# A change to a kernel

A Trainium2 kernel in raw Bass. Each change is traced through the code before it is run; then its result is given, and at the end why.

## The inputs

From the reference program:

~~~python
kernel_name = 'mk_xattn_ffn_d2_seqx_r8_8733a9'
~~~

The reference program's inputs, by name, type and shape:

~~~text
x: float32 [8, 128, 128]
ctx_1024: float32 [8, 128, 128]
L0_xattn_wqg: float32 [128]
L0_xattn_bqg: float32 [128]
L0_xattn_wkg: float32 [128]
L0_xattn_bkg: float32 [128]
L0_xattn_wvg: float32 [128]
L0_xattn_bvg: float32 [128]
L0_xattn_wql: float32 [128]
L0_xattn_bql: float32 [128]
L0_xattn_wkl: float32 [128]
L0_xattn_bkl: float32 [128]
L0_xattn_wvl: float32 [128]
L0_xattn_bvl: float32 [128]
L0_xattn_wp: float32 [128]
L0_xattn_bp: float32 [128]
L0_ffn_sim_matrix: float32 [128, 16]
L0_ffn_gates: float32 [16]
L0_ffn_q_proj: float32 [16, 128, 64]
L0_ffn_k_proj: float32 [16, 128, 64]
L0_ffn_v_proj: float32 [16, 128, 64]
L0_ffn_o_proj: float32 [16, 64, 128]
L1_xattn_Wk: float32 [128, 128]
L1_xattn_bk: float32 [128]
L1_xattn_Wq: float32 [128, 128]
L1_xattn_bq: float32 [128]
L1_xattn_Wc: float32 [128, 128]
L1_xattn_bc: float32 [128]
L1_ffn_Wg: float32 [128, 8]
L1_ffn_W1: float32 [8, 128, 176]
L1_ffn_W2: float32 [8, 128, 176]
L1_ffn_W3: float32 [8, 176, 128]
L1_ffn_Ws1: float32 [128, 352]
L1_ffn_Ws2: float32 [128, 352]
L1_ffn_Ws3: float32 [352, 128]
~~~

## The kernel

This version passes the check below. Parts that the changes do not touch are left out, as marked.

~~~python
import math
from contextlib import ExitStack
import concourse.bass as bass
from concourse import mybir
F32 = mybir.dt.float32
F32R = mybir.dt.float32r
BF16 = mybir.dt.bfloat16
I32 = mybir.dt.int32
U32 = mybir.dt.uint32
ALU = mybir.AluOpType
ACT = mybir.ActivationFunctionType
AX = mybir.AxisListType
NB = 8
T = 128
C = 128
H0, D0 = 4, 32
E0, HD = 16, 64
H1, D1 = 16, 8
E1, HID = 8, 176
HS = 2 * HID
HALF = NB // 2
EPS = 1e-5
NEG = -1e30
RUP = HS + E1 * HID
NSHARED = HS // 128
NROUTED = E1 * HID // 128
NCH = NSHARED + NROUTED + 1
S0_SCALE = C ** -0.5
A_SCALE = HD ** -0.5
S1_SCALE = D1 ** -0.5
Q3 = 4 * NB + 3
NU = 2 * NB
F4 = 56
W4 = 13
SLOT = 8
MIX_EARLY = (0, 0, 0, 0, 0, -8, 4, -4)
SCORE_EARLY = (88, 56, 12, 4, 4, 4, 4, 4)
ATT_EARLY = (0, 0, 0, 0, 0, 0, 0, 0)
FIRST_EARLY = 0
SECOND_EARLY = 0
LAST = SLOT * (F4 + 2 * NCH + 4)
ON_POOL = 2 * NCH - 2
BY_PE = 3
WQG, BQG, WQL, BQL, WVG, BVG, WVL, BVL, WP = range(9)
R_BP, R_BC, R_BK, R_BQ = range(4)
def bc(ap, axis, n):
    a = ap.unsqueeze(axis)
    shape = list(a.shape)
    shape[axis] = n
    return a.to_broadcast(shape)
def build(nc, x_d, ctx_d, ctxT_d, cols_d, rows_d, kv_d, wattn_d, wqkv_d, wo_d, wa_d, wb_d, wdn_d, wg_d, out_d):
    starts, ends = {}, {}
    with ExitStack() as ctx:
        def sb(name, shape, dt=F32):
            t = ctx.enter_context(nc.sbuf_tensor(name, shape, dt))
            ends[name] = nc.sbuf_base
            starts[name] = nc.sbuf_base - math.prod(shape[1:]) * mybir.dt.size(dt)
            return t
        def over(name, shape, dt, under, skip=0):
            at = starts[under] + skip
            assert at + math.prod(shape[1:]) * mybir.dt.size(dt) <= ends[under]
            return nc.alloc_sbuf_tensor_at(name, shape, dt, offset=at)
        def sem(name):
            return ctx.enter_context(nc.semaphore(name))
        xr = sb("xr", [T, NB, C])
        cx = sb("cx", [T, NB, C])
        cxT = sb("cxT", [C, NB * T])
        colsim = sb("colsim", [C, 9 + E0])
        cols, sim = colsim[:, 0:9], colsim[:, 9:9 + E0]
        rowv = sb("rowv", [128, 4 * C + E0])
        rows = rowv[:, 0:4 * C].rearrange("p (a c) -> p a c", c=C)
        gates = rowv[:, 4 * C:4 * C + E0]
        kv = sb("kv", [C, 4, D0])
        wattn = sb("wattn", [C, 3, C])
        wqkv = sb("wqkv", [C, E0, 3 * HD])
        wo = sb("wo", [2 * HD, E0 // 2, C])
        wa = sb("wa", [C, RUP])
        wb = sb("wb", [C, RUP])
        wdn = sb("wdn", [128, NCH, C])
        wg = sb("wg", [C, E1])
        ident = sb("ident", [128, 128])
        identb = sb("identb", [128, 128], BF16)
        ones = sb("ones", [128, 128])
        causal = sb("causal", [T, T])
        orderi = sb("orderi", [128, E0], I32)
        order = sb("order", [128, E0])
        wp2 = sb("wp2", [C, 1])
        part16 = sb("part16", [128, E0])
        part8 = sb("part8", [128, E1])
        identr = sb("identr", [128, 128], F32R)
        sel = sb("sel", [128, E0, 128], BF16)
        selw = sb("selw", [128, E1, HID], BF16)
        st = sb("st", [128, 4, NB, 6])
        mv = sb("mv", [128, 4, NB, 2])
        ve = sb("ve", [128, 4, NB])
        rstd = sb("rstd", [128, 4, NB])
        hn = sb("hn", [128, NB])
        rhn = sb("rhn", [128, NB])
        xna = sb("xna", [T, NB, C])
        xnb = sb("xnb", [T, NB, C])
        xn2T = sb("xn2T", [C, NB, T])
        xn4T = xn2T[:, :, :].rearrange("p b t -> p (b t)")
        kw = sb("kw", [C, 2, 2, HALF, D0])
        kb = sb("kb", [C, 2, D0])
        cm = sb("cm", [C, 2, 2 * HALF])
        cs = sb("cs", [C, 2, 2 * HALF])
        sim2 = sb("sim2", [C, E0])
        simn = sb("simn", [C, E0])
        sgate = sb("sgate", [128, E0])
        lg = sb("lg", [T, NB, E0])
        ga = sb("ga", [T, NB, E0])
        f1 = sb("f1", [T, NB, E0])
        f2 = sb("f2", [T, NB, E0])
        gv = sb("gv", [T, 6, NB])
        best = sb("best", [T, HALF, 8])
        where = sb("where", [T, HALF, 8], U32)
        wheref = sb("wheref", [T, HALF, 2])
        gin = sb("gin", [T, NB, E0])
        gex = sb("gex", [T, NB, E0])
        rw = sb("rw", [T, NB, E0])
        parts = sb("parts", [T, 2, 128], BF16)
        partsT = sb("partsT", [128, 2, T], BF16)
        rwT = sb("rwT", [HALF * E0, 2, T])
        wparts = sb("wparts", [T, HALF, 128], BF16)
        wT = sb("wT", [128, HALF * T], BF16)
        hm = sb("hm", [C, 2, E0, T])
        qk = sb("qk", [T, 2, 2 * HD])
        v2 = sb("v2", [T, 2, 2, HD])
        qkT = sb("qkT", [HD, 2, 2, T])
        s2 = sb("s2", [T, 2, T])
        mx2 = sb("mx2", [T, NB])
        nmx2 = sb("nmx2", [T, NB])
        den2 = sb("den2", [T, NB])
        rden2 = sb("rden2", [T, NB])
        pn = sb("pn", [T, 2, T])
        pT2 = sb("pT2", [T, 2, T])
        aT = sb("aT", [2 * HD, 2, T])
        m16 = sb("m16", [128, E0])
        mixT = sb("mixT", [2 * HD, E0 // 2, T])
        qf = sb("qf", [T, C])
        qsp = sb("qsp", [T, 16, 4, D1])
        ks = sb("ks", [128, NB, 4, T], F32R)
        qs = sb("qs", [128, NB, 4, T], F32R)
        xn3T = sb("xn3T", [C, T])
        vm = sb("vm", [T, 2, H1, 32])
        ksp = sb("ksp", [T, NB * H1, 4, D1])
        exT = sb("exT", [T, 2, 4, 4 * T])
        negm = sb("negm", [T, 2, 4, 4])
        msp = sb("msp", [T, 4, 4, 4 * D1], F32R)
        ysb = sb("ysb", [128, 4, T])
        ry = sb("ry", [T, H1])
        yq = sb("yq", [T, H1, D1])
        yT = sb("yT", [C, 2, T])
        vT = exT[:, 0, :, :].rearrange("p a n -> p (a n)").rearrange("p (v n) -> p v n", v=2)
        bd = exT[:, 1, :, :].rearrange("p a n -> p (a n)").rearrange("p (f v i n) -> p f v i n", f=2, v=2, i=HALF)
        early = mixT[:, :, :].rearrange("p r t -> p (r t)")
        sc = early[:, 0:512].rearrange("p (f v i e) -> p f v i e", f=2, v=2, i=HALF)
        sc2 = early[:, 512:1024].rearrange("p (f v i e) -> p f v i e", f=2, v=2, i=HALF)
        ff = hm[:, :, :, :].rearrange("p a e t -> p (a e t)").rearrange("p (k n) -> p k n", n=4 * T)
        gated, hid = ff[:, 0:2, :], ff[:, 2:5, :]
        ww = ff[:, 5:8, :]
        ww_d = nc.dram_tensor("ww_rows", (2 * E1, HALF * T), F32, kind="Internal").ap()
        wwT = sb("wwT", [E1 * HALF, 2, T])
        rww = sb("rww", [T, E1, HALF])
        outT = xna[:, :, :].rearrange("p b c -> p (b c)").rearrange("p (h n) -> p h n", h=2)
        x4hi = over("x4hi", [C, NB * T], F32R, "wqkv")
        x4lo = over("x4lo", [C, NB * T], F32R, "wqkv", 4 * NB * T)
        walo = over("walo", [C, RUP], F32R, "wa")
        wblo = over("wblo", [C, RUP], F32R, "wb")
        wdlo = over("wdlo", [128, NCH, C], F32R, "wdn")
        wahi = over("wahi", [C, RUP], F32R, "ksp")
        wbhi = over("wbhi", [C, RUP], F32R, "ksp", 4 * RUP)
        wdhi = sb("wdhi", [128, NCH, C], F32R)
        hparts = qs[:, :, :, :].rearrange("p b g t -> p (b g t)").rearrange("p (k n) -> p k n", n=4 * T)
        hhi, hlo = hparts[:, 0:3, :], hparts[:, 3:6, :]
        rwb = [exT[:, i, :, :].rearrange("p a n -> p (a n)").rearrange("p (e t) -> p e t", t=T) for i in range(2)]
        rwm = [over(f"rwm{i}", [2 * HD, E0 // 2, T], F32, "qs", 2048 * (4 + 2 * i)) for i in range(2)]
        rw_d = nc.dram_tensor("rw_rows", (NB * E0, T), F32, kind="Internal").ap()
        psum = ctx.enter_context(nc.psum_tensor("psum", [128, 8, 512], F32))
        PB = [psum[:, i, :] for i in (0, 4, 1, 5, 2, 6, 7, 3)]
        score_pair, turned_pair = psum[:, 2:4, :], psum[:, 0:2, :]
        ld_x = [sem(f"ld_x{i}") for i in range(2)]
        ld_ctx = [sem(f"ld_ctx{i}") for i in range(2)]
        ld_vec = sem("ld_vec"); ld_cols = sem("ld_cols")
        ld_ctxT = sem("ld_ctxT")
        ld_attn = sem("ld_attn")
        ld_qkv = sem("ld_qkv")
        ld_o = sem("ld_o")
        ld_up = sem("ld_up")
        ld_dn = sem("ld_dn")
        c_id = sem("c_id"); c_ones = sem("c_ones"); c_pool = sem("c_pool"); pool_step = sem("pool_step")
        c_part = sem("c_part"); c_sel = sem("c_sel")
        zeroed = sem("zeroed")
        dve_step = sem("dve_step")
        ve_ready = sem("ve_ready"); rstd_ready = sem("rstd_ready")
        ve_mix = sem("ve_mix"); rstd_mix = sem("rstd_mix"); ve_att = sem("ve_att"); rstd_att = sem("rstd_att")
        hn_ready = sem("hn_ready"); rhn_ready = sem("rhn_ready")
        k1_used = sem("k1_used"); s_used = sem("s_used"); x1_stats = sem("x1_stats"); x1_ready = sem("x1_ready"); lg_used = sem("lg_used")
        x2_ready = sem("x2_ready"); klo_ready = sem("klo_ready"); kone_ready = sem("kone_ready"); khi_ready = sem("khi_ready"); x3_ready = sem("x3_ready"); xbc_ready = sem("xbc_ready")
        nmx_ready = sem("nmx_ready"); rw_stored = sem("rw_stored")
# ... lines 201 to 233 left out
        def bs(hf):
            return slice(HALF * hf, HALF * hf + HALF)
        def head_rows(h):
            return slice(D0 * h, D0 * h + D0)
        def chunk_rows(ch):
            return min(128, RUP - 128 * ch)
        def is_routed(k):
            return NSHARED <= k % NCH < NSHARED + NROUTED
        def n_routed(k):
            return NROUTED * (k // NCH) + min(max(k % NCH + 1 - NSHARED, 0), NROUTED)
        def experts_of(r):
            u = 128 * ((r - 1) % NROUTED)
            while u < 128 * ((r - 1) % NROUTED) + 128:
                n = min(HID - u % HID, 128 - u % 128)
                yield u // HID, u % 128, n
                u += n
        def ww_loaded(r):
            return 16 * sum(len(list(experts_of(i))) for i in range(BY_PE + 1, r + 1) if i % 3 == r % 3)
        def routed_chunk(r):
            return (r - 1) // NROUTED * NCH + NSHARED + (r - 1) % NROUTED
        def rwm_of(b):
            return 0 if b in (1, 3, 5) else 1
        def rwm_turn(b):
            return (1, 1, 2, 2, 3, 3, 4, 5)[b]
        def at_mix(b, u):
            return SLOT * 4 * b + u - MIX_EARLY[b]
        def at_score(b, u):
            return SLOT * (Q3 + 2 * b) + u - SCORE_EARLY[b]
        def at_att(b, u):
            return SLOT * (Q3 + 2 * b) + u - ATT_EARLY[b]
        def at_once(u):
            return u
        def at_first(k, u):
            return SLOT * (F4 + k) + u - (FIRST_EARLY, SECOND_EARLY)[k]
        def at_tail(hf, u, v):
            return at_att(NB - 1, v) if hf else at_att(HALF - 1, u)
        def quarter(j):
            return slice(32 * j, 32 * j + 32)
        def score_bank(j):
            return 4 + 3 * (j % 2)
        def turned_score_bank(j):
            return 2 * (j % 2)
        def key_bank(hf):
            return 0 if hf else 5
        def turned_key_bank(b):
            return (6, 7, 7, 3, 7, 3, 7, 3)[b]
        def keys_of(hf):
            return slice(HALF * H1 * hf, HALF * H1 * hf + HALF * H1)
        def router_bank(hf):
            return 5 if hf else 6
        def gate_bank(k):
            return 4 if k < 2 else (0, 2)[k % 2] if k < 6 else (0, 2, 3, 4)[k % 4]
        def up_bank(k):
            return 7 if k < 2 or k % 2 else 1
        def by_dma(k):
            return is_routed(k) and n_routed(k) > BY_PE
        def b_read(eng, k):
            if is_routed(k):
                eng.wait_ge(prod_ready, n_routed(k))
            else:
                eng.wait_ge(hid_ready, k + 1)
# ... lines 295 to 312 left out
            def store_rw(hf):
                rows_of = slice(HALF * E0 * hf, HALF * E0 * hf + HALF * E0)
                sp.wait_ge(rwT_ready, hf + 1)
                sp.dma_start(rw_d[rows_of, :], rwT[:, hf, :]).then_inc(rw_stored, 16)
                sp.wait_ge(rw_stored, 16 * (hf + 1))
# ... lines 318 to 325 left out
            def load_rwm(b):
                if b >= 2:
                    sp.wait_ge(mix_ready, b if b == NB - 1 else b - 1)
                for j in range(2):
                    sp.dma_start(rwm[rwm_of(b)][HD * j:HD * j + HD, :, :],
                                 rw_d[E0 * b:E0 * b + E0, :].rearrange("(r j) t -> j r t", j=2)[j, :, :].partition_broadcast(HD)).then_inc(ld_rwm[rwm_of(b)], 16)
# ... lines 332 to 342 left out
            def store_ww(hf):
                sp.wait_ge(wwT_ready, hf + 1)
                sp.dma_start(ww_d[E1 * hf:E1 * hf + E1, :].rearrange("e (b t) -> (e b) t", t=T), wwT[:, hf, :]).then_inc(ww_stored, 16)
                sp.wait_ge(ww_stored, 16 * (hf + 1))
# ... lines 347 to 353 left out
            def store_out(hf):
                sp.wait_ge(out_ready, hf + 1)
                sp.dma_start(out_d[:, 512 * hf:512 * hf + 512], outT[:, hf, :]).then_inc(stored, 16)
# ... lines 357 to 368 left out
        def _(pool):
            steps = [0]
            def link(ins):
                steps[0] += 1
                ins.then_inc(pool_step, 1)
                pool.wait_ge(pool_step, steps[0])
# ... lines 375 to 379 left out
            def power(dst, src, signal):
                nc.gpsimd.tensor_tensor(dst, src, m16[:, 0:src.shape[1]], ALU.pow).then_inc(signal, 1)
            def rstd_of(n, k, b0, b1, taken=ve_ready, signal=rstd_ready):
                pool.wait_ge(taken, n)
                power(rstd[:, k, b0:b1], ve[:, k, b0:b1], signal)
# ... lines 385 to 404 left out
            def fill_vm(b):
                if b >= 2:
                    pool.wait_ge(pv_done, b - 1)
                nc.gpsimd.tensor_copy(vm[:, b % 2, :, 0:D1], cx[:, b, :].rearrange("p (h i) -> p h i", i=D1)).then_inc(vm_ready, 1)
            def add_bc(b):
                pool.wait_ge(xn3_ready, b + 1)
                nc.gpsimd.tensor_tensor(xr[:, b, :], xr[:, b, :], rows[:, R_BC, :], ALU.add).then_inc(xbc_ready, 1)
            pool.wait_ge(ld_ctx[0], 16)
            pool.wait_ge(ld_ctx[1], 16)
            def low_part(dst, src, hi):
                return nc.gpsimd.tensor_tensor(dst, src, hi.bitcast(F32), ALU.subtract)
# ... lines 416 to 422 left out
            def split_x4(hf):
                cols4 = slice(512 * hf, 512 * hf + 512)
                pool.wait_ge(x4hi_ready, hf + 1)
                low_part(x4lo[:, cols4], xn4T[:, cols4], x4hi[:, cols4]).then_inc(x4lo_ready, 1)
            def split_hidden(k):
                n = chunk_rows(k % NCH)
                pool.wait_ge(hhi_ready, k + 1)
                if k >= 3:
                    pool.wait_ge(down_done, k - 2)
                low_part(hlo[0:n, k % 3, :], hid[0:n, k % 3, :], hhi[0:n, k % 3, :]).then_inc(hlo_ready, 1)
            for s in range(LAST):
# ... lines 434 to 447 left out
                for k in range(2):
                    if s == at_first(k, 8):
                        split_hidden(k)
                if s % SLOT == 0 and 2 <= s // SLOT - F4 - 1 < ON_POOL:
                    split_hidden(s // SLOT - F4 - 1)
        @block.scalar
        def _(act):
# ... lines 455 to 460 left out
            def scaled_values(v, w, b):
                act.wait_ge(ld_ctxT, 16)
                nc.scalar.activation(vT[:, v, :], cxT[:, :], ACT.Identity, bias=cols[:, b:b + 1],
                                     scale=cols[:, w:w + 1]).then_inc(vT_ready, 1)
            def take_x1(hf):
                act.wait_ge(x1_stats, hf + 1)
                nc.scalar.activation(xr[:, bs(hf), :].rearrange("p b c -> p (b c)"), PB[4 + hf][:, :], ACT.Copy).then_inc(x1_ready, 1)
            def exp_channels(hf):
                act.wait_ge(sc_ready, hf + 1)
                nc.scalar.activation(sc2[:, hf, :, :, :], sc[:, hf, :, :, :], ACT.Exp, scale=S0_SCALE).then_inc(sce_ready, 1)
            def take_xn2T(hf):
                act.wait_ge(xn2T_ps, hf + 1)
                nc.scalar.activation(xn2T[:, bs(hf), :].rearrange("p b t -> p (b t)"), PB[6 + hf][:, :], ACT.Copy).then_inc(xn2T_ready, 1)
            def gate_exp(hf):
                act.wait_ge(gin_ready, hf + 1)
                nc.scalar.activation(gex[:, 0:HALF, :], gin[:, 0:HALF, :], ACT.Exp).then_inc(gex_ready, 1)
            def take_rwT(hf):
                act.wait_ge(rwT_ps, hf + 1)
                nc.scalar.activation(rwT[:, hf, :], PB[7 if hf else 2][0:HALF * E0, 0:T], ACT.Copy).then_inc(rwT_ready, 1)
            def high_keys(hf):
                act.wait_ge(kp_ready, hf + 1)
                nc.scalar.activation(ksp[:, keys_of(hf), 0:4:2, :].bitcast(F32R), bc(PB[key_bank(hf)][:, :].rearrange("p (h d) -> p h d", d=D1), 2, 2),
                                     ACT.Copy).then_inc(khi_ready, 1)
            def take_ks(b):
                act.wait_ge(ksT_ps, b + 1)
                nc.scalar.activation(ks[:, b, :, :].rearrange("p g t -> p (g t)"), PB[turned_key_bank(b)][:, :], ACT.Copy).then_inc(ks_ready, 1)
# ... lines 487 to 505 left out
            def wide_marks():
                nc.scalar.activation(selw[:, :, :], bc(part8[:, :], 2, HID), ACT.Copy).then_inc(c_sel, 1)
# ... lines 508 to 514 left out
            def take_qkT(b):
                act.wait_ge(qkT_ps, b + 1)
                if b >= 2:
                    act.wait_ge(s2_ps, b - 1)
                nc.scalar.activation(qkT[:, b % 2, :, :].rearrange("p a t -> p (a t)"), PB[1][0:HD, 0:2 * T], ACT.Copy).then_inc(qkT_ready, 1)
# ... lines 520 to 526 left out
            def take_pT(b):
                act.wait_ge(pT2_ps, b + 1)
                if b >= 2:
                    act.wait_ge(aT_ps, b - 1)
                nc.scalar.activation(pT2[:, b % 2, :], PB[3][:, 0:T], ACT.Copy).then_inc(pT2_ready, 1)
            def take_aT(b):
                act.wait_ge(aT_ps, b + 1)
                if b >= 2:
                    act.wait_ge(mix_ready, b - 1)
                nc.scalar.activation(aT[:, b % 2, :], PB[3][:, 0:T], ACT.Copy).then_inc(aT_ready, 1)
            def take_xn3T(b):
                act.wait_ge(xn3T_ps, b + 1)
                if b >= 1:
                    act.wait_ge(qp_ready, b)
                nc.scalar.activation(xn3T[:, :], PB[6][:, 0:T], ACT.Copy).then_inc(xn3T_ready, 1)
            def take_qs(b):
                act.wait_ge(qsT_ps, b + 1)
                if b >= HALF:
                    act.wait_ge(mix_ready, NB - 2 if b < 6 else NB)
                nc.scalar.activation(qs[:, b, :, :].rearrange("p g t -> p (g t)"), PB[6][:, :], ACT.Copy).then_inc(qs_ready, 1)
# ... lines 547 to 554 left out
            def take_marked(b):
                act.wait_ge(qm_ps, b + 1)
                nc.scalar.activation(qs[:, b, :, :].rearrange("p g t -> p (g t)"), PB[1][:, :], ACT.Copy).then_inc(qm_ready, 1)
            def take_y(b):
                act.wait_ge(pv_done, b + 1)
                if b >= 1:
                    act.wait_ge(z_ps, b)
                nc.scalar.activation(ysb[:, :, :].rearrange("p g t -> p (g t)"), PB[3][:, :], ACT.Copy).then_inc(y_ready, 1)
            def take_yT(b):
                act.wait_ge(yT_ps, b + 1)
                if b >= 2:
                    act.wait_ge(c_ready, b - 1)
                nc.scalar.activation(yT[:, b % 2, :], PB[3][:, 0:T], ACT.Copy).then_inc(yT_ready, 1)
            def take_x3(b):
                act.wait_ge(x3_stats, b + 1)
                nc.scalar.activation(xr[:, b, :], PB[5][:, 0:C], ACT.Copy).then_inc(x3_ready, 1)
            def take_xn4T(hf):
                act.wait_ge(xn4T_ps, hf + 1)
                nc.scalar.activation(xn4T[:, 512 * hf:512 * hf + 512], PB[router_bank(hf)][:, :], ACT.Copy).then_inc(xn4T_ready, 1)
                act.wait_ge(xn4T_ready, hf + 1)
                nc.scalar.activation(x4hi[:, 512 * hf:512 * hf + 512], xn4T[:, 512 * hf:512 * hf + 512], ACT.Copy).then_inc(x4hi_ready, 1)
# ... lines 576 to 591 left out
            def router_softmax(hf):
                act.wait_ge(rin_ready, hf + 1)
                nc.scalar.activation(gv[:, 2, 0:HALF], gv[:, 3, 0:HALF], ACT.Tanh, scale=0.5).then_inc(rex_ready, 1)
# ... lines 595 to 610 left out
            def result(hf):
                act.wait_ge(down_done, NCH * (hf + 1))
                nc.scalar.activation(outT[:, hf, :], PB[5 if hf else 6][:, :], ACT.Copy).then_inc(out_ready, 1)
            for s in range(LAST):
# ... lines 615 to 657 left out
                for b in range(NB):
                    if s == at_att(b, 40):
                        take_y(b)
                    if s == at_att(b, 51):
                        take_yT(b)
                    if s == at_att(b, 66):
                        take_x3(b)
                    if s == at_att(b, 16):
                        take_marked(b)
                for hf in range(2):
                    if s == at_tail(hf, 72, 120):
                        take_xn4T(hf)
                    if s == at_tail(hf, 88, 136):
                        router_softmax(hf)
                    if s == at_tail(hf, 128, 176):
                        take_wT(hf)
                if s % SLOT == 0 and 0 <= s // SLOT - W4 < NCH:
                    high_weights(s // SLOT - W4)
                for k in range(2):
                    if s == at_first(k, 0):
                        silu(k)
                if s % SLOT == 0 and 2 <= s // SLOT - F4 < 2 * NCH:
                    silu(s // SLOT - F4)
                for k in range(2):
                    if s == at_first(k, 8):
                        high_hidden(k)
                if s % SLOT == 0 and 2 <= s // SLOT - F4 - 1 < 2 * NCH:
                    high_hidden(s // SLOT - F4 - 1)
        @block.vector
        def _(dve):
            steps = [0]
            def link(ins):
                steps[0] += 1
                ins.then_inc(dve_step, 1)
                dve.wait_ge(dve_step, steps[0])
            V = nc.vector
            def stats(k, b0, b1, signal=ve_ready):
                for b in range(b0, b1):
                    ins = V.bn_stats(st[:, k, b, :], xr[:, b, :])
                link(ins)
                spread_of(k, b0, b1, signal)
            def spread_of(k, b0, b1, signal=ve_ready):
                for b in range(b0, b1):
                    ins = V.bn_aggr(mv[:, k, b, :], st[:, k, b, :])
                link(ins)
                V.tensor_scalar(ve[:, k, b0:b1], mv[:, k, b0:b1, 1], EPS, None, ALU.add).then_inc(signal, 1)
            def normalise(dst, k, b0, b1, n, signal, taken=rstd_ready):
                dve.wait_ge(taken, n)
                if taken is rstd_att:
                    dve.wait_ge(x3_ready, b1)
                if k == 1:
                    dve.wait_ge(x1_ready, 2 if b0 else 1)
                for b in range(b0, b1):
                    ins = V.tensor_scalar(dst[:, b, :], xr[:, b, :], mv[:, k, b, 0:1], rstd[:, k, b:b + 1],
                                          ALU.subtract, ALU.mult)
                ins.then_inc(signal, 1)
            def eight_best(e):
                for i in range(HALF):
                    ins = V.max(best[:, i, :], lg[:, i, 0:e])
                link(ins)
            def places(e):
                for i in range(HALF):
                    ins = V.max_index(where[:, i, :], best[:, i, :], lg[:, i, 0:e])
                link(ins)
                link(V.tensor_copy(wheref[:, :, :], where[:, :, 0:2]))
            def two_best(e):
                a, b = f1[:, 0:HALF, 0:e], f2[:, 0:HALF, 0:e]
                V.tensor_tensor(a, bc(wheref[:, :, 0], 2, e), bc(order[:, 0:e], 1, HALF), ALU.is_equal)
                return V.tensor_tensor(b, bc(wheref[:, :, 1], 2, e), bc(order[:, 0:e], 1, HALF), ALU.is_equal)
            def weigh(e, n, mask, p):
                link(V.tensor_tensor(p, gex[:, 0:n, 0:e], mask, ALU.mult))
                link(V.tensor_reduce(gv[:, 4, 0:n], p, AX.X, ALU.add))
                link(V.reciprocal(gv[:, 5, 0:n], gv[:, 4, 0:n]))
                return V.tensor_tensor(p, p, bc(gv[:, 5, 0:n], 2, e), ALU.mult)
            def three_parts(p, into, signal):
                n, e = p.shape[1], p.shape[2]
                left = ga[:, 0:n, 0:e]
                link(V.tensor_copy(into[0], p))
                link(V.tensor_tensor(left, p, into[0], ALU.subtract))
                link(V.tensor_copy(into[1], left))
                link(V.tensor_tensor(left, left, into[1], ALU.subtract))
                V.tensor_copy(into[2], left).then_inc(signal, 1)
            def prepare():
                dve.wait_ge(ld_cols, 16 * 5)
                V.tensor_scalar(wp2[:, :], cols[:, WP:WP + 1], 2.0, None, ALU.mult)
                for v, q in enumerate((BQG, BQL)):
                    V.tensor_scalar(kb[:, v, :], kv[:, 2 * v + 1, :], float(T), cols[:, q:q + 1], ALU.mult, ALU.mult)
                V.tensor_tensor(sim2[:, :], sim, sim, ALU.mult).then_inc(sim2_ready, 1)
            def marks():
                dve.wait_ge(c_id, 1)
                V.tensor_reduce(part16[:, :], ident[:, 0:3 * E0].rearrange("p (m e) -> p e m", m=3), AX.X, ALU.add)
                V.tensor_reduce(part8[:, :], ident[:, 0:3 * E1].rearrange("p (m e) -> p e m", m=3), AX.X, ALU.add).then_inc(c_part, 1)
            def sim_norm():
                dve.wait_ge(simsum_ready, 1)
                V.tensor_scalar(sim2[:, :], PB[7][:, 0:E0], 1e-24, None, ALU.max).then_inc(ssq_ready, 1)
            def gate_levels():
                dve.wait_ge(ld_vec, 16)
                V.tensor_scalar(rows[:, R_BQ, :], rows[:, R_BQ, :], S1_SCALE, None, ALU.mult)
                dve.wait_ge(egate_ready, 1)
                link(V.tensor_scalar(sgate[:, :], sgate[:, :], 1.0, None, ALU.add))
                V.reciprocal(sgate[:, :], sgate[:, :])
            def key_terms(hf):
                dve.wait_ge(k1_ready, hf + 1)
                for v in range(2):
                    ins = V.tensor_tensor(kw[:, hf, v, :, :], PB[1 + 2 * hf][:, 0:HALF * D0].rearrange("p (b e) -> p b e", e=D0),
                                          bc(kv[:, 2 * v, :], 1, HALF), ALU.mult)
                ins.then_inc(k1_used, 1)
                dve.wait_ge(k1_used, hf + 1)
                for v, q in enumerate((BQG, BQL)):
                    V.scalar_tensor_tensor(out=kw[:, hf, v, :, :], in0=kw[:, hf, v, :, :], scalar=cols[:, q:q + 1],
                                           in1=bc(kb[:, v, :], 1, HALF), op0=ALU.mult, op1=ALU.add)
            def channel_scores(hf, step):
                w = sc[:, hf, :, :, :].rearrange("p v i e -> p (v i) e")
                if step == 0:
                    dve.wait_ge(s_ready, hf + 1)
                    bank = PB[2 * hf]
                    qk_sum = bank[:, 0:HALF * D0].rearrange("p (b e) -> p b e", e=D0)
                    q_sum = bank[:, HALF * D0:HALF * D0 + HALF]
                    for v in range(2):
                        V.tensor_tensor(sc[:, hf, v, :, :], qk_sum, bc(kv[:, 2 * v, :], 1, HALF), ALU.mult)
                    for v in range(2):
                        ins = V.tensor_tensor(sc2[:, hf, v, :, :], bc(q_sum, 2, D0), bc(kv[:, 2 * v + 1, :], 1, HALF), ALU.mult)
                    ins.then_inc(s_used, 1)
                if step == 1:
                    dve.wait_ge(s_used, hf + 1)
                    link(V.tensor_tensor(sc[:, hf, :, :, :], sc[:, hf, :, :, :], sc2[:, hf, :, :, :], ALU.add))
                    for v, q in enumerate((WQG, WQL)):
                        ins = V.scalar_tensor_tensor(out=sc[:, hf, v, :, :], in0=sc[:, hf, v, :, :], scalar=cols[:, q:q + 1],
                                                     in1=kw[:, hf, v, :, :], op0=ALU.mult, op1=ALU.add)
                    link(ins)
                if step == 2:
                    link(V.tensor_reduce(cm[:, hf, :], w, AX.X, ALU.max))
                    V.tensor_tensor(w, w, bc(cm[:, hf, :], 2, D0), ALU.subtract).then_inc(sc_ready, 1)
            def low_keys(hf):
                dve.wait_ge(khi_ready, hf + 1)
                V.tensor_tensor(ksp[:, keys_of(hf), 1, :], PB[key_bank(hf)][:, :].rearrange("p (h d) -> p h d", d=D1),
                                ksp[:, keys_of(hf), 0, :], ALU.subtract).then_inc(klo_ready, 1)
            def channel_softmax(hf):
                w = sc[:, hf, :, :, :].rearrange("p v i e -> p (v i) e")
                e = sc2[:, hf, :, :, :].rearrange("p v i e -> p (v i) e")
                dve.wait_ge(zeroed, 1)
                dve.wait_ge(sce_ready, hf + 1)
                link(V.tensor_reduce(cs[:, hf, :], e, AX.X, ALU.add))
                link(V.reciprocal(cs[:, hf, :], cs[:, hf, :]))
                link(V.scalar_tensor_tensor(out=w, in0=e, scalar=wp2[:, 0:1], in1=bc(cs[:, hf, :], 2, D0), op0=ALU.mult, op1=ALU.mult))
            def turn_heads(hf):
                w = sc[:, hf, :, :, :].rearrange("p v i e -> p (v i) e")
                for h in range(H0):
                    r = head_rows(h)
                    ins = V.transpose(bd[r, hf, :, :, r].rearrange("p v i e -> p (v i) e"), w[r, :, :])
                ins.then_inc(bd_ready, 1)
            def after_channels(hf):
                dve.wait_ge(att_ready, hf + 1)
                for i in range(HALF):
                    ins = V.bn_stats(st[:, 1, HALF * hf + i, :], PB[4 + hf][:, C * i:C * i + C])
                ins.then_inc(x1_stats, 1)
                dve.wait_ge(x1_stats, hf + 1)
                spread_of(1, HALF * hf, HALF * hf + HALF)
            def norms(hf):
                n = hn[:, bs(hf)]
                link(V.tensor_tensor(n, rstd[:, 1, bs(hf)], rstd[:, 1, bs(hf)], ALU.mult))
                link(V.scalar_tensor_tensor(out=n, in0=n, scalar=float(C), in1=mv[:, 1, bs(hf), 1], op0=ALU.mult, op1=ALU.mult))
                V.tensor_scalar(n, n, 1e-24, None, ALU.max).then_inc(hn_ready, 1)
            def gate(hf, step):
                l, g0, mark = lg[:, 0:HALF, :], best[:, :, 0], f1[:, 0:HALF, :]
                if step == 0:
                    dve.wait_ge(lg_ps, hf + 1)
                    dve.wait_ge(rhn_ready, hf + 1)
                    V.tensor_tensor(l, PB[5 if hf else 1][:, 0:HALF * E0].rearrange("p (b e) -> p b e", e=E0),
                                    bc(rhn[:, bs(hf)], 2, E0), ALU.mult).then_inc(lg_used, 1)
                    dve.wait_ge(lg_used, hf + 1)
                    link(V.tensor_tensor(l, l, bc(sgate[:, :], 1, HALF), ALU.subtract))
                    eight_best(E0)
                    link(V.tensor_scalar(gv[:, 5, 0:HALF], g0, 0.0, None, ALU.max))
                    V.scalar_tensor_tensor(out=gin[:, 0:HALF, :], in0=l, scalar=0.0, in1=bc(gv[:, 5, 0:HALF], 2, E0),
                                           op0=ALU.max, op1=ALU.subtract).then_inc(gin_ready, 1)
                if step == 1:
                    places(E0)
                if step == 2:
                    link(two_best(E0))
                    link(V.tensor_tensor(f1[:, 0:HALF, :], f1[:, 0:HALF, :], f2[:, 0:HALF, :], ALU.add))
                if step == 3:
                    link(V.scalar_tensor_tensor(out=mark, in0=bc(g0, 2, E0), scalar=0.0, in1=mark, op0=ALU.is_le, op1=ALU.mult))
                    link(V.scalar_tensor_tensor(out=f2[:, 0:HALF, :], in0=l, scalar=0.0, in1=mark, op0=ALU.is_gt, op1=ALU.max))
                if step == 4:
                    dve.wait_ge(gex_ready, hf + 1)
                    weigh(E0, HALF, f2[:, 0:HALF, :], rw[:, bs(hf), :]).then_inc(rw_ready, 1)
                if step == 5:
                    dve.wait_ge(rw_ready, 1)
                    dve.wait_ge(zeroed, 2)
                    three_parts(rw[:, 0:2, :], [parts[:, :, E0 * j:E0 * j + E0] for j in range(3)], parts_ready)
            V.memset(ones[:, :], 1.0).then_inc(c_ones, 1)
            dve.wait_ge(ld_x[0], 16)
            stats(0, 0, HALF)
            dve.wait_ge(c_pool, 2)
            V.tensor_copy(order[:, :], orderi[:, :])
            marks()
            prepare()
            normalise(xna, 0, 0, HALF, 1, xn1_ready)
            key_terms(0)
            for step in range(3):
                channel_scores(0, step)
            sim_norm()
            dve.wait_ge(ld_x[1], 16)
            for b in range(HALF, NB):
                last = V.bn_stats(st[:, 0, b, :], xr[:, b, :])
            link(last)
            channel_softmax(0)
            turn_heads(0)
            spread_of(0, HALF, NB)
            low_keys(0)
            key_terms(1)
            after_channels(0)
            normalise(xna, 0, HALF, NB, 2, xn1_ready)
            gate_levels()
            normalise(xnb, 1, 0, HALF, 3, xn2_ready)
            norms(0)
            dve.wait_ge(simr_ready, 1)
            V.tensor_tensor(simn[:, :], sim, sim2[:, :], ALU.mult).then_inc(simn_ready, 1)
            channel_scores(1, 0)
            for step in range(6):
                gate(0, step)
            low_keys(1)
            channel_scores(1, 1)
            def scale_hidden(i):
                b, q = i // 4, i % 4
                if i >= 8:
                    dve.wait_ge(qkv_done, i - 7)
                if b < 2:
                    dve.wait_ge(rb_ready, i + 1)
                    weights = PB[4 if i % 2 == 0 else 6][:, :].rearrange("p (e t) -> p e t", e=4)
                else:
                    dve.wait_ge(ld_rwb[b % 2][q], 16 * (b // 2))
                    weights = rwb[b % 2][:, 4 * q:4 * q + 4, :]
                V.tensor_tensor(hm[:, b % 2, 4 * q:4 * q + 4, :], bc(xn2T[:, b, :], 1, 4), weights, ALU.mult).then_inc(hm_ready, 1)
            def split_q(b):
                dve.wait_ge(qp_ready, b + 1)
                if b >= 1:
                    dve.wait_ge(qsT_ps, b)
                link(V.scalar_tensor_tensor(out=qf[:, :], in0=PB[6][:, 0:C], scalar=S1_SCALE, in1=rows[:, R_BQ, :],
                                            op0=ALU.mult, op1=ALU.add))
                q = qf[:, :].rearrange("p (h d) -> p h d", d=D1)
                link(V.tensor_copy(qsp[:, :, 0:2, :].bitcast(F32R), bc(q, 2, 2)))
                if b == 0:
                    dve.wait_ge(zeroed, 4)
                V.tensor_tensor(qsp[:, :, 2, :], q, qsp[:, :, 0, :], ALU.subtract).then_inc(qsp_ready, 1)
            def softmax2_max(b):
                dve.wait_ge(s2_ps, b + 1)
                V.tensor_tensor_reduce(s2[:, b % 2, :], PB[1][:, 0:T], causal[:, :], 1.0, NEG, ALU.add, ALU.max,
                                       mx2[:, b:b + 1]).then_inc(s2_ready, 1)
                dve.wait_ge(s2_ready, b + 1)
                V.tensor_scalar(nmx2[:, b:b + 1], mx2[:, b:b + 1], -A_SCALE, None, ALU.mult).then_inc(nmx_ready, 1)
            def softmax2_norm(b):
                dve.wait_ge(p2_ready, b + 1)
                link(V.reciprocal(rden2[:, b:b + 1], den2[:, b:b + 1]))
                V.tensor_scalar(pn[:, b % 2, :], pn[:, b % 2, :], rden2[:, b:b + 1], None, ALU.mult).then_inc(pn_ready, 1)
            def mix(b):
                dve.wait_ge(ld_rwm[rwm_of(b)], 32 * rwm_turn(b))
                dve.wait_ge(aT_ready, b + 1)
                if b >= 1:
                    dve.wait_ge(o_ready, b)
                V.tensor_tensor(mixT[:, :, :], bc(aT[:, b % 2, :], 1, E0 // 2), rwm[rwm_of(b)][:, :, :], ALU.mult).then_inc(mix_ready, 1)
            def after_mixture(b):
                dve.wait_ge(o_ready, b + 1)
                V.tensor_tensor(xr[:, b, :], xr[:, b, :], PB[5][:, 0:C], ALU.add).then_inc(x2_ready, 1)
                dve.wait_ge(x2_ready, b + 1)
                stats(2, b, b + 1, ve_mix)
            def softmax3(h):
                b, p = h // 2, h % 2
                dve.wait_ge(s3_ready, h + 1)
                if b >= 2:
                    dve.wait_ge(msp_ready, b - 1)
                V.tensor_reduce(negm[:, b % 2, 2 * p:2 * p + 2, :], score_pair.rearrange("p j (g k) -> p j g k", g=4),
                                AX.X, ALU.max, negate=True).then_inc(mx3_ready, 1)
            def split_m(b):
                if b == 0:
                    dve.wait_ge(zeroed, 5)
                else:
                    dve.wait_ge(qm_ps, b)
                dve.wait_ge(mx3_ready, 2 * b + 2)
                hi, lo = [msp[:, :, :, 3 * D1 + i].rearrange("p g j -> p j g") for i in range(2)]
                link(V.tensor_copy(hi, negm[:, b % 2, :, :]))
                V.tensor_tensor(lo, negm[:, b % 2, :, :], hi.bitcast(F32), ALU.subtract).then_inc(msp_ready, 1)
            def divide(b):
                dve.wait_ge(z_ps, b + 1)
                bank = PB[3][:, :].rearrange("p (h c) -> p h c", c=32)
                link(V.reciprocal(ry[:, :], bank[:, :, D1]))
                if b >= 1:
                    dve.wait_ge(yT_ps, b)
                V.tensor_tensor(yq[:, :, :], bank[:, :, 0:D1], bc(ry[:, :], 2, D1), ALU.mult).then_inc(z_used, 1)
            def after_attention(b):
                dve.wait_ge(c_ready, b + 1)
                V.bn_stats(st[:, 3, b, :], PB[5][:, 0:C]).then_inc(x3_stats, 1)
                dve.wait_ge(x3_stats, b + 1)
                spread_of(3, b, b + 1, ve_att)
            def route(hf, step):
                if step == 0:
                    dve.wait_ge(rt_ps, hf + 1)
                    V.tensor_copy(lg[:, 0:HALF, 0:E1], PB[router_bank(hf)][:, 0:HALF * E1].rearrange("p (b e) -> p b e", e=E1)).then_inc(rt_used, 1)
                    dve.wait_ge(rt_used, hf + 1)
                    eight_best(E1)
                    V.tensor_tensor(gv[:, 3, 0:HALF], best[:, :, 1], best[:, :, 0], ALU.subtract).then_inc(rin_ready, 1)
                if step == 1:
                    places(E1)
                if step == 2:
                    link(two_best(E1))
            def route_weights(hf, step):
                if step == 0:
                    dve.wait_ge(rex_ready, hf + 1)
                    V.tensor_scalar(gv[:, 4, 0:HALF], gv[:, 2, 0:HALF], -0.5, 0.5, ALU.mult, ALU.add)
                    link(V.tensor_scalar(gv[:, 5, 0:HALF], gv[:, 2, 0:HALF], 0.5, 0.5, ALU.mult, ALU.add))
                    a, b = f1[:, 0:HALF, 0:E1], f2[:, 0:HALF, 0:E1]
                    V.tensor_tensor(a, a, bc(gv[:, 4, 0:HALF], 2, E1), ALU.mult)
                    link(V.tensor_tensor(b, b, bc(gv[:, 5, 0:HALF], 2, E1), ALU.mult))
                    if hf:
                        dve.wait_ge(wwT_ps, 1)
                    V.tensor_tensor(rww[:, :, :].rearrange("p e b -> p b e"), a, b, ALU.add).then_inc(ww_ready, 1)
                if step == 1 and hf == 0:
                    dve.wait_ge(ww_ready, 1)
                    dve.wait_ge(zeroed, 3)
                    three_parts(rww[:, :, :].rearrange("p e b -> p b e"), [wparts[:, :, E1 * j:E1 * j + E1] for j in range(3)], wparts_ready)
# ... lines 979 to 1009 left out
            for s in range(LAST):
# ... lines 1011 to 1072 left out
                for k in range(2):
                    if s == at_first(k, 0):
                        hidden(k)
                if s % SLOT == 0 and 2 <= s // SLOT - F4 < 2 * NCH:
# ... lines 1077 to 1080 left out
        def _(pe):
# ... lines 1082 to 1101 left out
            def add_rows(bank, r):
                pe.wait_ge(ld_vec, 16)
                pe.wait_ge(c_id, 1)
                mm(bank[:, :], ident[:, :], bc(rows[:, r, :], 1, HALF), start=True, stop=False)
            def add_x(hf):
                pe.wait_ge(ld_x[hf], 16)
                mm(PB[4 + hf][:, :], ident[:, :], xr[:, bs(hf), :].rearrange("p b c -> p (b c)"), start=False, stop=False)
# ... lines 1109 to 1226 left out
            def scores2(b):
                pe.wait_ge(qkT_ready, b + 1)
                mm(PB[1][:, 0:T], qkT[:, b % 2, 0, :], qkT[:, b % 2, 1, :], start=True, stop=True).then_inc(s2_ps, 1)
# ... lines 1230 to 1236 left out
            def attend2(b):
                pe.wait_ge(pT2_ready, b + 1)
                mm(PB[3][:, 0:T], v2[:, b % 2, :, :].rearrange("p j d -> p (j d)"), pT2[:, b % 2, :], start=True, stop=True).then_inc(aT_ps, 1)
# ... lines 1240 to 1257 left out
            def project_q(b):
                pe.wait_ge(xn3T_ready, b + 1)
                mm(PB[6][:, 0:C], xn3T[:, :], wattn[:, 1, :], start=True, stop=True).then_inc(qp_ready, 1)
            def turn_q(b):
                pe.wait_ge(qsp_ready, b + 1)
                for g in range(4):
                    last = tr(PB[6][:, T * g:T * g + T], qsp[:, 4 * g:4 * g + 4, :, :].rearrange("p j a d -> p (j a d)"), ident[:, :])
                last.then_inc(qsT_ps, 1)
# ... lines 1266 to 1312 left out
            def turn_y(b):
                pe.wait_ge(y_ready, b + 1)
                for g in range(4):
                    last = tr(PB[3][:, T * g:T * g + T], ysb[:, g, :], ident[:, :])
                last.then_inc(z_ps, 1)
            def turn_divided(b):
                pe.wait_ge(z_used, b + 1)
                tr(PB[3][:, 0:T], yq[:, :, :].rearrange("p h d -> p (h d)"), ident[:, :]).then_inc(yT_ps, 1)
# ... lines 1321 to 1327 left out
            def project_c(b):
                pe.wait_ge(yT_ready, b + 1)
                mm(PB[5][:, 0:C], yT[:, b % 2, :], wattn[:, 2, :], start=False, stop=True).then_inc(c_ready, 1)
            def turn_x4(hf):
                if hf:
                    pe.wait_ge(x3_ready, NB)
                else:
                    pe.wait_ge(qs_ready, NB)
                pe.wait_ge(xn4_ready, HALF * hf + HALF)
                for i in range(HALF):
                    last = tr(PB[router_bank(hf)][:, T * i:T * i + T], xnb[:, HALF * hf + i, :], ident[:, :])
                last.then_inc(xn4T_ps, 1)
            def router(hf):
                pe.wait_ge(xn4T_ready, hf + 1)
                if hf == 0:
                    pe.wait_ge(ld_up, 48)
                for i in range(HALF):
                    b = HALF * hf + i
                    last = mm(PB[router_bank(hf)][:, E1 * i:E1 * i + E1], xn4T[:, T * b:T * b + T], wg[:, :], start=True, stop=True)
                last.then_inc(rt_ps, 1)
            def turn_w(hf):
                pe.wait_ge(rt_used, hf + 1)
                pe.wait_ge(ww_ready, hf + 1)
                tr(PB[router_bank(hf)][0:E1 * HALF, 256:256 + T], rww[:, :, :].rearrange("p e b -> p (e b)"), ident[:, :]).then_inc(wwT_ps, 1)
                if hf:
                    return
                pe.wait_ge(wparts_ready, hf + 1)
                for i in range(HALF):
                    last = tr(PB[router_bank(hf)][:, 0:256].bitcast(BF16)[:, T * i:T * i + T], wparts[:, HALF * hf + i, :], identb[:, :])
                last.then_inc(wT_ps, 1)
            def up(k):
                hf, ch = k // NCH, k % NCH
                n = chunk_rows(ch)
                c0 = 128 * ch
                cols4 = slice(512 * hf, 512 * hf + 512)
                def three(bank, hi, lo):
                    for j, (w, x) in enumerate(((hi, x4hi), (hi, x4lo), (lo, x4hi))):
                        last = mm(bank[0:n, :], w[:, c0:c0 + n], x[:, cols4], start=(j == 0), stop=(j == 2))
                    return last
                if k == 0:
                    pe.wait_ge(mx3_ready, NU)
                elif k == 1:
                    pe.wait_ge(hid_ready, 1)
                elif k == 2:
                    pe.wait_ge(ex_ready, NU)
                    pe.wait_ge(qm_ready, NB)
                elif k == 3:
                    pe.wait_ge(ex_ready, NU)
                    pe.wait_ge(hid_ready, 2)
                else:
                    if k < 6:
                        pe.wait_ge(gated_ready, k - 1)
                    elif k == 6:
                        pe.wait_ge(hid_ready, 5)
                    else:
                        pe.wait_ge(hid_ready, k - 3)
                    b_read(pe, k - 2)
                pe.wait_ge(x4lo_ready, hf + 1)
                if hf == 0:
                    pe.wait_ge(wlo_ready, ch + 1)
                three(PB[gate_bank(k)], wahi, walo)
                last = three(PB[up_bank(k)], wbhi, wblo)
                if is_routed(k) and n_routed(k) <= BY_PE:
                    r = n_routed(k)
                    if r == 1:
                        pe.wait_ge(yT_ready, NB)
                    if r == 2:
                        pe.wait_ge(hid_ready, 2)
                    if r == 3:
                        pe.wait_ge(hid_ready, routed_chunk(1) + 1)
                    pe.wait_ge(wT_ready, 1)
                    last = mm(PB[3 if r % 2 == 1 else 4][:, :], selw[:, :, :].rearrange("p e j -> p (e j)")[:, c0 - 128 * NSHARED:c0 - 128 * NSHARED + 128],
                              wT[:, 512 * hf:512 * hf + 512], start=True, stop=True)
                last.then_inc(up_ready, 1)
            def down(k):
                hf, ch = k // NCH, k % NCH
                n = chunk_rows(ch)
                bank = PB[5 if hf else 6]
                pe.wait_ge(hhi_ready, k + 1)
                if k == 0:
                    pe.wait_ge(wT_ready, 1)
                if k == NCH:
                    pe.wait_ge(wwT_ready, 2)
                for j, (w, h) in enumerate(((wdhi, hhi), (wdlo, hhi), (wdhi, hlo))):
                    if j == 2:
                        pe.wait_ge(hlo_ready, k + 1)
                    last = mm(bank[:, :], w[0:n, ch, :], h[0:n, k % 3, :], start=(ch == 0 and j == 0), stop=(ch == NCH - 1 and j == 2))
                last.then_inc(down_done, 1)
                if ch == 0:
                    pe.wait_ge(x3_ready, HALF * (hf + 1))
                    for i in range(HALF):
                        mm(bank[:, T * i:T * i + T], xr[:, HALF * hf + i, :], ident[:, :], start=False, stop=False)
            spread(0)
            spread(1)
            for s in range(LAST):
                if s == at_once(0):
                    turn_keys(4)
                if s == at_once(8):
                    turn_keys(5)
                if s == at_once(16):
                    turn_keys(6)
                if s == at_once(24):
                    turn_keys(7)
                if s == at_once(16):
                    attend_channels(1)
                if s == at_once(40):
                    turn_x2(1)
                if s == at_once(48):
                    gate_logits(1)
                if s == at_once(88):
                    turn_rw(1)
                for b in reversed(range(NB)):
                    if s == at_mix(b, 36):
                        turn_qk(b)
                    if s == at_mix(b, 46):
                        scores2(b)
                    if s == at_mix(b, 72):
                        turn_p(b)
                    if s == at_mix(b, 80):
                        attend2(b)
                    if s == at_mix(b, 92):
                        project_o(b)
                    if s == at_mix(b, 122):
                        turn_x3(b)
                    if s == at_mix(b, 126):
                        project_q(b)
                    if s == at_mix(b, 140):
                        turn_q(b)
                if s % SLOT == 0 and s // SLOT + 2 < 8:
                    spread(s // SLOT + 2)
                if s % SLOT == 0 and s // SLOT < 4 * NB:
                    project(s // SLOT)
                for b in range(NB):
                    if s == at_score(b, 0):
                        scores3(2 * b)
                    if s == at_score(b, 8):
                        scores3(2 * b + 1)
                for b in range(NB):
                    if s == at_att(b, 24):
                        turned_scores(2 * b)
                    if s == at_att(b, 28):
                        turned_scores(2 * b + 1)
                for b in range(NB):
                    if s == at_att(b, 40):
                        attend3(b)
                    if s == at_att(b, 48):
                        turn_y(b)
                    if s == at_att(b, 62):
                        bring_x(b)
                    if s == at_att(b, 52):
                        turn_divided(b)
                    if s == at_att(b, 64):
                        project_c(b)
                    if s == at_att(b, 18):
                        mark_queries(b)
                for hf in range(2):
                    if s == at_tail(hf, 72, 120):
                        turn_x4(hf)
                    if s == at_tail(hf, 80, 128):
                        router(hf)
                    if s == at_tail(hf, 128, 176):
                        turn_w(hf)
                for k in range(2):
                    if s == at_first(k, 0):
                        up(k)
                if s % SLOT == 0 and 2 <= s // SLOT - F4 < 2 * NCH:
                    up(s // SLOT - F4)
                for k in range(2):
                    if s == at_first(k, 24):
                        down(k)
                if s % SLOT == 0 and 2 <= s // SLOT - F4 - 3 < 2 * NCH:
                    down(s // SLOT - F4 - 3)
def kernel(**inputs):
    import numpy as np
    import concourse.bacc as bacc
    from concourse.bass_utils import run_bass_kernel_spmd
    a = {k: np.asarray(v) for k, v in inputs.items()}
    xa, fa, xb, fb = "L0_xattn_", "L0_ffn_", "L1_xattn_", "L1_ffn_"
    ctx = a["ctx_1024"]
    kvecs = np.stack([a[xa + n] for n in ("wkg", "bkg", "wkl", "bkl")])
    first = 128 * NSHARED
    laid = {
        "x": a["x"].transpose(1, 0, 2),
        "ctx": ctx.transpose(1, 0, 2),
        "ctxT": ctx.reshape(NB * T, C).T,
        "cols": np.stack([a[xa + n] for n in ("wqg", "bqg", "wql", "bql", "wvg", "bvg", "wvl", "bvl", "wp")] + list(a[fa + "sim_matrix"].T), axis=1),
        "rows": np.concatenate([a[xa + "bp"], a[xb + "bc"], a[xb + "bk"], a[xb + "bq"], a[fa + "gates"]]),
        "kv": kvecs.reshape(4, H0, D0).transpose(1, 0, 2).reshape(H0, 4 * D0),
        "wattn": np.stack([a[xb + n].T for n in ("Wk", "Wq", "Wc")], axis=1),
        "wqkv": np.concatenate([a[fa + n] for n in ("q_proj", "k_proj", "v_proj")], axis=2).transpose(1, 0, 2),
        "wo": a[fa + "o_proj"].reshape(E0 // 2, 2 * HD, C).transpose(1, 0, 2),
        "wa": np.concatenate([a[fb + "Ws1"][:, :first], a[fb + "W1"].transpose(1, 0, 2).reshape(C, E1 * HID), a[fb + "Ws1"][:, first:]], axis=1),
        "wb": np.concatenate([a[fb + "Ws2"][:, :first], a[fb + "W2"].transpose(1, 0, 2).reshape(C, E1 * HID), a[fb + "Ws2"][:, first:]], axis=1),
        "wdn": np.concatenate([a[fb + "Ws3"][:first], a[fb + "W3"].reshape(E1 * HID, C), a[fb + "Ws3"][first:]], axis=0),
        "wg": a[fb + "Wg"],
    }
    nc = bacc.Bacc("TRN2", target_bir_lowering=False, num_devices=1)
    arrays, args = {}, []
    for name, v in laid.items():
        v = np.ascontiguousarray(v)
        arrays[f"{name}_dram"] = v
        args.append(nc.dram_tensor(f"{name}_dram", v.shape, mybir.dt.from_np(v.dtype), kind="ExternalInput").ap())
    out = nc.dram_tensor("out_dram", (C, NB * T), F32, kind="ExternalOutput").ap()
    build(nc, *args, out)
    r = run_bass_kernel_spmd(nc, [arrays], core_ids=[0])
    return np.ascontiguousarray(r.results[0]["out_dram"].reshape(C, NB, T).transpose(1, 2, 0))
~~~

## The check

Each version is built for the chip and then run in the instruction-level simulator with its race detector on. The run must end, and the outputs must be finite and agree with the reference within bounds. A version can fail by a data race, a semaphore race, a deadlock, NaN or inf, wrong values, a read of memory that it has not written, or a refusal by the build. The simulator fills memory that was never written with NaN and refuses most reads of bytes that still belong to an earlier tile. The race detector takes semaphore waits and drains, with what follows from them, as order. Queue order serves between TensorE's matmuls and transposes, except in the row-tile case below; on another engine it does not order a compute instruction's write after an earlier compute instruction's read, whatever the distance. It also counts as data races, when nothing orders them, two engines on one PSUM bank and 32-partition quadrant, reads included; two matmuls from different row tiles of one tiling mode into one bank and quadrant; and two Pool instructions in which different Q7 cores both read or both write the same 16 partitions, the cores being counted from each operand's start partition. A wait on an engine's compute instruction covers its earlier compute instructions. Most reads of SBUF or PSUM bytes last written under another tensor's name are refused, padding included.

## Change 1, to the kernel above

~~~diff
--- before.py
+++ after.py
@@ -36,8 +36,8 @@
 MIX_EARLY = (0, 0, 0, 0, 0, -8, 4, -4)
 SCORE_EARLY = (88, 56, 12, 4, 4, 4, 4, 4)
 ATT_EARLY = (0, 0, 0, 0, 0, 0, 0, 0)
-FIRST_EARLY = 0
-SECOND_EARLY = 0
+FIRST_EARLY = 24
+SECOND_EARLY = 16
 LAST = SLOT * (F4 + 2 * NCH + 4)
 ON_POOL = 2 * NCH - 2
 BY_PE = 3
@@ -815,6 +815,7 @@
                 spread_of(1, HALF * hf, HALF * hf + HALF)
             def norms(hf):
                 n = hn[:, bs(hf)]
+                dve.wait_ge(rstd_ready, 3 + hf)
                 link(V.tensor_tensor(n, rstd[:, 1, bs(hf)], rstd[:, 1, bs(hf)], ALU.mult))
                 link(V.scalar_tensor_tensor(out=n, in0=n, scalar=float(C), in1=mv[:, 1, bs(hf), 1], op0=ALU.mult, op1=ALU.mult))
                 V.tensor_scalar(n, n, 1e-24, None, ALU.max).then_inc(hn_ready, 1)
~~~

### Trace

1. Hunks in order.
 - `FIRST_EARLY` 0→24 and `SECOND_EARLY` 0→16 move every use of `at_first(k, u)`: PE `up(0/1)` and `down(0/1)`, ACT `silu` and `high_hidden`, DVE `hidden`, Pool `split_hidden`. Affected: banks PB[4], PB[7], PB[6]; buffers `gated`, `hid`, `hhi`, `hlo`; semaphores `up_ready`, `gated_ready`, `hid_ready`, `hhi_ready`, `hlo_ready`, `down_done`.
 - `norms(hf)` gains `dve.wait_ge(rstd_ready, 3 + hf)` ahead of its read of `rstd[:, 1, bs(hf)]`.

2. New slots. `at_first(k, u)` = `SLOT * (F4 + k) + u - early`. For k=0 this is 448 + u - 24 = 424 + u. For k=1 it is 456 + u - 16 = 440 + u.
 - `up`, `silu`, `hidden`: 424 and 440 (were 448, 456).
 - `high_hidden`, `split_hidden`: 432 and 448 (were 456, 464).
 - `down`: 448 and 464 (were 472, 480).
 - From k=2 nothing moves: `up(2)` is at 464, `down(2)` at 488, and the last `up` is k = 2*NCH-1. With NSHARED = 352//128 = 2, NROUTED = 1408//128 = 11 and NCH = 14, that k is 27, at slot 664.

3. Does `up(0)` at 424 overwrite live scores? It writes PB[4] and PB[7], which are physical banks 2 and 3, the same as `score_pair`. The last `scores3(15)` sits at `at_score(7, 8)` = 392 + 8 - 4 = 396, ahead of it on PE. `pe.wait_ge(mx3_ready, NU)` needs 16 maxima, the last from `softmax3(15)`, so the DVE readers are finished. `turned_scores(14)` and `turned_scores(15)` are at 416 and 420 and use `turned_pair`, banks 0 and 1. No conflict arises there.

4. Are `up(0)`'s operands available at 424? `x4lo_ready` 1 follows from `turn_x4(0)` on PE at `at_tail(0, 72)` = 328 + 72 = 400, then ACT `take_xn4T(0)` at 400, then Pool `split_x4(0)`, whose slot is left out. The PE side precedes 424. `wlo_ready` 1 comes from weight splitting, partly left out.

5. `up(1)` at 440 waits `hid_ready` 1. DVE `hidden(0)` is at 424 and needs `up_ready` 1 from PE 424. At 440 PE issues `turn_y(7)` earlier in the loop body than `up(1)`; its `y_ready` comes from ACT `take_y(7)` at 432. No cycle shows in these lines; `silu`, `hidden` and `high_hidden` are partly left out.

6. What does `down(0)` wait for at 448? Its first lines are `pe.wait_ge(hhi_ready, k + 1)` and, for k == 0, `pe.wait_ge(wT_ready, 1)`. The accumulation bank is PB[6], which equals `router_bank(0)`, where the routing-weight transposes land, so this wait guards the bank.
 The input for `wT` is made by `turn_w(0)`, the only printed place that does `last.then_inc(wT_ps, 1)`. Its PE slot is `at_tail(0, 128, 176)` = `at_att(3, 128)` = 8 * (35 + 6) + 128 - 0 = 456. `take_wT(0)` on ACT has the same slot, 456; its body is left out, but its place and the name `wT_ready` tie it to the copy of those transposes.

7. PE order by hand, leaving out the stages of b = 5 and 6: 424 `up(0)`, 432 `attend3(7)`, 440 `turn_y(7)` and `up(1)`, 444 `turn_divided(7)`, 448 `down(0)`, 454 `bring_x(7)`, 456 `project_c(7)` and `turn_w(0)`. In the old version `down(0)` was at 472, after 456. Now the PE stream stops at 448 with `wT_ready` = 0, because `wT_ps` is still 0.
 ACT can pass `high_hidden(0)` at 432, `silu(1)` at 440 and `high_hidden(1)` at 448, then reaches `take_wT(0)` at 456, which has no transposes to take. The Trainium skill's architecture page states that each engine has its own instruction stream and meets the others only through semaphores, so a PE wait holds back the `turn_w(0)` written behind it. The queue's LDWEIGHTS pull-ahead does not carry a later transpose past that wait. The cycle is PE wait on `wT_ready` → ACT `take_wT(0)` → `wT_ps` → PE `turn_w(0)` behind the wait.

8. Could another increment satisfy `wT_ready` sooner? The name is also awaited in `up` for routed chunks (r = 1 to 3), from k=2 at 464, after 456. That use fits a single producer after `turn_w(0)`. No printed line increments it elsewhere.

9. The added wait in `norms`: `norms(0)` follows `normalise(xnb, 1, 0, HALF, 3, ...)`, which has already waited `rstd_ready` 3. `norms(1)` waits for 4, which matches the fourth spread: 0/first, 0/second, 1/first, 1/second. Its call site is left out. The wait supplies order and adds no write.

10. `down(1)` at 464 would follow 456 and is harmless. The moved `down(0)` is the deciding fault: it depends on program order alone, so it occurs on every schedule. The forecast is that PE blocks at `down(0)` and the kernel never ends.

Verdict before the run: it deadlocks (chance of passing: 4 in 100).

### Result

The version deadlocked.

~~~text
DeadlockException: Deadlock detected!
simulate(): machine quiescent with 35 timeline(s) still parked — deadlock:
  core 0 I-134: parked on SemWait { wait: SyncWait { sync_type: semaphore, id: 244, ant_name: Some("wwT_ready"), wait_mode: sem_ge_imm, wait_value: Some(1), wait_reg: None }, receive_overhead_ns: 0 }
  core 0 I-1804: parked on SemWait { wait: SyncWait { sync_type: semaphore, id: 217, ant_name: Some("c_ready"), wait_mode: sem_ge_imm, wait_value: Some(8), wait_reg: None }, receive_overhead_ns: 7 }
  core 0 I-3380: parked on SemWait { wait: SyncWait { sync_type: semaphore, id: 228, ant_name: Some("wT_ready"), wait_mode: sem_ge_imm, wait_value: Some(1), wait_reg: None }, receive_overhead_ns: 29 }
[cut]
~~~

## Trying a fix

Step 7 of the trace found it. I-3380, parked on wT_ready for 1, fits PE at down(0), slot 448. I-1804 lacks c_ready 8 because project_c(7), slot 456, stands behind it; I-134 lacks wwT_ready 1, likely through turn_w(0). The message is cut. Only down's offset must grow.

~~~diff
--- before.py
+++ after.py
@@ -1495,5 +1495,5 @@
                     up(s // SLOT - F4)
                 for k in range(2):
-                    if s == at_first(k, 24):
+                    if s == at_first(k, 32):
                         down(k)
                 if s % SLOT == 0 and 2 <= s // SLOT - F4 - 3 < 2 * NCH:
~~~

down(0) moves to slot 456, where project_c(7) and turn_w(0) stand earlier in the loop body, so wT_ready can arrive. down(1) moves to 472, before down(2) at 488. up, silu, hidden and the splits keep their early slots. All waits stay. The risk is a left-out wait or bank 7 reader whose order relied on the old slots, and races in the tail that the deadlock hid; the printed lines show neither. Chance of passing: 80 in 100.

The patched version passed the check.

The patch cures the fault. `down(0)` sits at slot 456, where the loop body issues `turn_w(0)` first, and the run ended without a race or wrong value. It gives up eight slots of the change's early placement for each of `down(0)` and `down(1)`, though both stay earlier than their old 472 and 480. `down(1)` at 464 already followed 456. The added wait in `norms` was not tested alone, and the patched version was not run on a chip.

## Why change 1 failed

The deciding rule comes from program order in the code and from the Trainium skill's architecture page: each engine runs its own instruction stream and meets the others only through semaphores. A wait therefore cannot be met by work that depends on an instruction behind it in the same stream. Before the change, slot 472 kept `down(0)` behind `turn_w(0)` at 456. A chip would hang too, though this was not run there.

The trace in hindsight. The forecast was right. Steps 6 and 7 decided it, and they hold. Steps 6 and 8 tied `wT_ready` to `take_wT` through its name, since that body is left out; the parked wait agrees with it. Step 5 left `silu`, `hidden` and `high_hidden` open, and step 4 left weight splitting open. The patched version keeps `up(0)` at 424 and `up(1)` at 440, so in the simulator neither these moves nor the added wait in `norms` fails.

To carry over. When a constant moves several stages earlier in a slot-driven schedule, compute the new slot of each moved consumer and of whatever feeds its waits. If an instruction on the same engine must run first to satisfy the wait, it must also be issued first.
